# A change to a kernel

A Trainium2 kernel in raw Bass. Each change is traced through the code before it is run; then its result is given, and at the end why.

## The inputs

From the reference program:

~~~python
kernel_name = 'mk_adaln_d1_jaxref_r8_563a82'
_drawn_inputs = setup_inputs
def setup_inputs(seed: int=0):
    np.random.seed(seed)
    _w = jnp.asarray
    def _L0_attn_setup():
        import jax, jax.numpy as jnp
        import numpy as np
        D_HEAD = 64
        MASK_FILL = -1000000.0
        key = jax.random.key(seed)
        ks = jax.random.split(key, 5)
        batch, seq, d_model, n_heads, d_head = (4, 256, 128, 16, D_HEAD)
        bound_qkv = float(np.sqrt(6.0 / (d_model + n_heads * d_head)))
        bound_out = float(np.sqrt(6.0 / (d_head + n_heads * d_model)))
        return {'resid': jax.random.normal(ks[0], (batch, seq, d_model), dtype=jnp.float32), 'W_Q': jax.random.uniform(ks[1], (d_model, n_heads, d_head), jnp.float32, -bound_qkv, bound_qkv), 'W_K': jax.random.uniform(ks[2], (d_model, n_heads, d_head), jnp.float32, -bound_qkv, bound_qkv), 'W_V': jax.random.uniform(ks[3], (d_model, n_heads, d_head), jnp.float32, -bound_qkv, bound_qkv), 'W_out': jax.random.uniform(ks[4], (d_head, n_heads, d_model), jnp.float32, -bound_out, bound_out), 'b_out': jnp.zeros((d_model,), dtype=jnp.float32)}
    _L0_attn_in = _L0_attn_setup()
    def _L0_ffn_setup():
        import jax, jax.numpy as jnp
        import numpy as np
        from jax import lax
        D = 128
        H = 512
        E = 8
        TOPK = 2
        key = jax.random.key(seed)
        ks = jax.random.split(key, 7)
        s = 0.02
        return {'x': jax.random.normal(ks[0], (2, 256, D), dtype=jnp.float32), 'W1': jax.random.normal(ks[1], (E, D, H), dtype=jnp.float32) * s, 'b1': jnp.zeros((E, H), dtype=jnp.float32), 'W2': jax.random.normal(ks[2], (E, H, D), dtype=jnp.float32) * s, 'b2': jnp.zeros((E, D), dtype=jnp.float32), 'Wr': jax.random.normal(ks[3], (D, E), dtype=jnp.float32) * s, 'br': jnp.zeros((E,), dtype=jnp.float32)}
    _L0_ffn_in = _L0_ffn_setup()
    _L0_c = _w((lambda *s: np.random.randn(*s).astype(np.float32) * 0.05)(16, 128))
    _L0_wmod = _w((lambda *s: np.random.randn(*s).astype(np.float32) * 0.05)(128, 6 * 128) * 128 ** (-0.5))
    _d = {'L0_attn_resid': _L0_attn_in['resid'], 'L0_attn_W_Q': _L0_attn_in['W_Q'], 'L0_attn_W_K': _L0_attn_in['W_K'], 'L0_attn_W_V': _L0_attn_in['W_V'], 'L0_attn_W_out': _L0_attn_in['W_out'], 'L0_attn_b_out': _L0_attn_in['b_out'], 'L0_ffn_W1': _L0_ffn_in['W1'], 'L0_ffn_b1': _L0_ffn_in['b1'], 'L0_ffn_W2': _L0_ffn_in['W2'], 'L0_ffn_b2': _L0_ffn_in['b2'], 'L0_ffn_Wr': _L0_ffn_in['Wr'], 'L0_ffn_br': _L0_ffn_in['br'], 'L0_c': _L0_c, 'L0_wmod': _L0_wmod}
    _x0 = _d['L0_attn_resid']
    _d['L0_attn_resid'] = jax.random.normal(jax.random.fold_in(jax.random.key(seed), 1), (16, 512, 128), dtype=_x0.dtype)
    del _x0
    return _d
def setup_inputs(seed=0):
    import zlib
    import numpy as np
    out = dict(_drawn_inputs(seed))
    spreads = {'L0_attn_b_out': (0.0, 0.338),
     'L0_ffn_b1': (0.0, 0.8),
     'L0_ffn_b2': (0.0, 0.487),
     'L0_ffn_br': (0.0, 0.46)}
    factors = {'L0_attn_W_Q': 8.0,
     'L0_attn_W_K': 8.0,
     'L0_attn_W_V': 4.134,
     'L0_attn_W_out': 4.081,
     'L0_ffn_W1': 5.97,
     'L0_ffn_W2': 5.39,
     'L0_ffn_Wr': 3.655}
    for name, (base, spread) in spreads.items():
        noise = np.random.default_rng([zlib.crc32(name.encode()), seed]).standard_normal(out[name].shape)
        drawn = base * np.exp(spread * noise) if base else spread * noise
        out[name] = jnp.asarray(drawn.astype(out[name].dtype))
    for name, factor in factors.items():
        out[name] = (out[name] * factor).astype(out[name].dtype)
    return out
~~~

## The kernel

This version passes the check below. Parts that the changes do not touch are left out, as marked.

~~~python
from contextlib import ExitStack
import concourse.bass as bass
from concourse import mybir
F32 = mybir.dt.float32
F32R = mybir.dt.float32r
ALU = mybir.AluOpType
ACT = mybir.ActivationFunctionType
AX = mybir.AxisListType
ds = bass.ds
P = 128
EPS = 1e-5
NEG = -1e30
# ... lines 13 to 27 left out
def adaln_moe_kernel(nc, resid, W_Q, W_K, W_V, W_out, b_out, W1, b1, W2, b2, Wr, br, c_in, wmod, out):
    B, S, D = resid.shape
    NH, DH = W_Q.shape[1], W_Q.shape[2]
    E, _, H = W1.shape
    NT = S // P
    NP = NH // 2
    HC = H // P
    QK = NH * DH
    SCALE = float(DH) ** -0.5
    assert D == P and S == 512 and DH == 64 and NP == 8 and E == 8 and HC == 4 and B >= 3
    with ExitStack() as ctx:
        def sb(name, shape, dt=F32, at=ctx):
            return at.enter_context(nc.sbuf_tensor(name, shape, dt))
        def sem(name):
            return ctx.enter_context(nc.semaphore(name))
        banks = ctx.enter_context(nc.psum_tensor("banks", [P, 8, 512], F32))
        q_bank, k_bank = banks[:, 0, :], banks[:, 1, :]
        s_banks = [banks[:, 2 + i, :] for i in range(4)]
        z_bank, g_bank = banks[:, 6, :], banks[:, 7, :]
        T_BANK = [g_bank, s_banks[0], z_bank, g_bank, s_banks[1]]
        S_BANK = [s_banks[0:2], s_banks[2:4], [z_bank, g_bank]]
# ... lines 49 to 51 left out
        gate_cols = sb("gate_cols", [P, 2, B])
        bo_gated = sb("bo_gated", [P, B])
        neg_half = sb("neg_half", [P, NT])
        b1_cols = sb("b1_cols", [P, E * HC])
# ... lines 56 to 66 left out
        def wait_alone(engine, semaphore, count):
            engine.wait_ge(semaphore, count)
            engine.nop(nofuse=True)
        def batches(engine, body):
            body(0, True, False)
            with engine.Fori(1, B - 1) as b:
# ... lines 73 to 102 left out
        with ExitStack() as pb:
            def sbb(name, shape, dt=F32):
                return sb(name, shape, dt, pb)
            assert QK == 2 * H and H == S and H == HC * D and 2 * HEAD_COLS == 5 * H
            w1_hi = sbb("w1_hi", [P, E, H], F32R)
            w1_lo = sbb("w1_lo", [P, E, H], F32R)
            w2_hi = sbb("w2_hi", [P, E, HC, D], F32R)
            w2_lo = sbb("w2_lo", [P, E, HC, D], F32R)
            hidden = sbb("hidden", [P, 2, HC, S])
            hid_lo = sbb("hid_lo", [P, 2, HC, S], F32R)
            hid_hi = sbb("hid_hi", [P, 2, HC, S], F32R)
            w_rows = sbb("w_rows", [P, E, S])
            y_w = sbb("y_w", [P, S])
            acc = sbb("acc", [P, S])
# ... lines 117 to 129 left out
            b1_rows = zv[0:E * HC, 1152:1152 + P]
# ... lines 131 to 152 left out
            acc_gated = sa("acc_gated", [P, S])
            y_result = sa("y_result", [P, NT, D])
            y_banks = [banks[:, 4, :], banks[:, 5, :]]
            hT_bank, wT_bank, out_bank = banks[:, 6, :], banks[:, 6, :], banks[:, 6, :]
            logit_bank = banks[:, 7, 0:NT * E]
            def tile_of(x, b, t):
                return x[:, ds(b * NT + t, 1), :].rearrange("p a d -> p (a d)")
            def w_parts(layer, e):
                if layer == 1:
                    return w1_hi[:, e, :], w1_lo[:, e, :]
                return tuple(w[:, e, :, :].rearrange("p c d -> p (c d)") for w in (w2_hi, w2_lo))
            def raw_of(layer, e):
                return w_raw[:, e, :]
# ... lines 166 to 177 stand in the diff
            r_T_ps, r_full, r_hi, r_lo = (sem(f"r_{n}") for n in ("T_ps", "full", "hi", "lo"))
            r_logit_ps, r_shift, r_exp, r_w, r_wT_ps, r_wT = (
                sem(f"r_{n}") for n in ("logit_ps", "shift", "exp", "w", "wT_ps", "wT"))
            w_written = sem("w_written")
            w_laid = [sem(f"w_laid_{e}") for e in range(E)]
            r_chain = sem("r_chain")
            hid_ps, hid, hid_hi_act, hid_hi_dve, hid_lo_ok = (
                sem(n) for n in ("hid_ps", "hid", "hid_hi_act", "hid_hi_dve", "hid_lo_ok"))
            y_ps, y_weighted, y_summed, y_gated, out_ps = (
                sem(n) for n in ("y_ps", "y_weighted", "y_summed", "y_gated", "out_ps"))
            y_out, stored = sem("y_out"), sem("stored")
            half_weighed, half_gated = sem("half_weighed"), sem("half_gated")
# ... lines 190 to 240 left out
            with nc.Block() as block:
                @block.sync
                def _(sp):
# ... lines 244 to 257 left out
                    for e in range(E):
                        sp.dma_start(raw_of(1, e), W1[e]).then_inc(load_expert[0][e], 16)
                    def load_second(e):
                        wait_split(sp, 1, e)
                        sp.dma_start(raw_of(2, e).rearrange("p (c d) -> p c d", c=HC),
                                     W2[e].rearrange("(c p) d -> p c d", p=P)).then_inc(load_expert[1][e], 16)
                    def lay_weights(b, first):
# ... lines 265 to 268 left out
                        for e in range(E):
                            if not first:
                                sp.wait_ge(y_weighted, expert(b - 1, e) + 1)
# ... lines 272 to 294 left out
                def _(pool):
                    def inv_std(b):
                        wait_alone(pool, ln_mv, NT * b + NT)
                        pool.tensor_scalar(var_eps[:, :], meanvar[:, :, 1], EPS, 1.0, ALU.add, ALU.mult)\
# ... lines 299 to 318 left out
                    pool.dma_start(wr_sb[:, :], Wr).then_inc(load_kept, 16)
                    pool.wait_ge(load_kept, 48)
                    def router_inv_std(b):
                        wait_alone(pool, r_mv, NT * b + NT)
                        pool.tensor_scalar(var_eps[:, :], meanvar[:, :, 1], EPS, 1.0, ALU.add, ALU.mult).then_inc(r_eps, 1)
                        pool.wait_ge(r_eps, b + 1)
                        pool.tensor_tensor(rstd[:, :], var_eps[:, :], neg_half[:, :], ALU.pow).then_inc(r_rstd, 1)
                    def summed(b, e):
                        return (E - 1) * b + e
                    def add_expert(b, e):
                        wait_alone(pool, y_weighted, expert(b, e) + 1)
# ... lines 330 to 339 stand in the diff
                                inv_std(b + 1)
                            if p == 2 and last:
                                router_inv_std(0)
                            wait_alone(pool, rden, pair(1, b, p) + 1)
                            for h in range(2):
                                for r in ROW_ORDER:
                                    at, n = ROW_AT[r], (r + 1) * P
                                    part = probs[:, p % 2, h, at:at + n]
                                    pool.tensor_scalar(part, part, rdenom[:, p % 2, 4 * h + r:4 * h + r + 1], 1.0,
# ... lines 349 to 369 stand in the diff
                    def split_product(ps, a, b):
                        pe.matmul(ps, a[0], b[0], start=True, stop=False)
                        pe.matmul(ps, a[1], b[0], start=False, stop=False)
                        return pe.matmul(ps, a[0], b[1], start=False, stop=True)
                    h_cols = (h_hi[:, :], h_lo[:, :])
                    def project_q(b, p):
                        pe.wait_ge(h_rest, b + 1)
                        if not isinstance(b, int) or b > 0 or p > 0:
                            pe.wait_ge(q_lo, pair(1, b, p))
                        cols = slice(p * P, (p + 1) * P)
                        split_product(q_bank, (wq[0][:, cols], wq[1][:, cols]), h_cols).then_inc(qk_ps, 1)
                    def project_k(b, p):
                        if not isinstance(b, int) or b > 0 or p > 0:
                            pe.wait_ge(k_lo, pair(1, b, p))
                        cols = slice(p * P, (p + 1) * P)
                        split_product(k_bank, (wk[0][:, cols], wk[1][:, cols]), h_cols).then_inc(qk_ps, 1)
                    def h_transposes(b):
                        pe.wait_ge(ln_xn, NT * b + NT)
                        for t in range(NT):
                            mm = pe.transpose(s_banks[3][:, t * P:(t + 1) * P], xn[:, t, :], ident[:, :])
# ... lines 390 to 445 left out
                    def values(b, p, n, i):
# ... lines 447 to 450 left out
                        toks, cols = slice(t * P, (t + 1) * P), slice(half * 512, half * 512 + 512)
                        split_product(s_banks[2 + n], (h_hi[:, toks], h_lo[:, toks]),
                                      (wv[0][:, cols], wv[1][:, cols])).then_inc(v_ps, 1)
                    def project_out(b, half, masked):
                        pe.wait_ge(z_done, pair(1, b, 4 * half + 4))
                        pe.wait_ge(s_masked, masked)
                        for p in range(4 * half, 4 * half + 4):
                            begin, end = p == 4 * half, p == 4 * half + 3
                            pe.matmul(s_banks[3], wo[0][:, p, :], z_hi[:, p, :], start=begin, stop=False)
                            pe.matmul(s_banks[3], wo[1][:, p, :], z_hi[:, p, :], start=False, stop=False)
                            mm = pe.matmul(s_banks[3], wo[0][:, p, :], z_lo[:, p, :], start=False, stop=end)
                        mm.then_inc(o_ps, 1)
                    def attention_T(b, masked):
# ... lines 464 to 466 left out
                        for t in range(NT):
                            mm = pe.transpose(s_banks[3][:, t * P:(t + 1) * P], attn_T[:, t * P:(t + 1) * P], ident[:, :])
# ... lines 469 to 484 left out
                    def first_chunk(b, e, c, begin):
                        if not begin:
                            pe.wait_ge(hid, HC * expert(b, e - 1) + c + 1)
                        cols = slice(c * P, (c + 1) * P)
                        pe.matmul(banks[:, c, :], w1_hi[:, e, cols], h_hi[:, :], start=True, stop=False)
                        pe.matmul(banks[:, c, :], w1_lo[:, e, cols], h_hi[:, :], start=False, stop=False)
                        pe.matmul(banks[:, c, :], w1_hi[:, e, cols], h_lo[:, :], start=False, stop=True)\
                            .then_inc(hid_ps, 1)
                    def first_layer(b, e):
                        if e == 0:
                            pe.wait_ge(r_lo, b + 1)
                        for c in range(HC):
                            first_chunk(b, e, c, False)
                    def second_layer(b, e, young):
                        y_bank = y_banks[e % 2]
                        if not young:
                            pe.wait_ge(y_weighted, expert(b, e) - 1)
                        for c in range(HC):
                            pe.wait_ge(hid_lo_ok, HC * expert(b, e) + c + 1)
                            hi, lo = hid_hi[:, e % 2, c, :], hid_lo[:, e % 2, c, :]
                            pe.matmul(y_bank, w2_hi[:, e, c, :], hi, start=(c == 0), stop=False)
                            pe.matmul(y_bank, w2_lo[:, e, c, :], hi, start=False, stop=False)
                            mm = pe.matmul(y_bank, w2_hi[:, e, c, :], lo, start=False, stop=(c == HC - 1))
                        mm.then_inc(y_ps, 1)
                    def sum_T(b):
                        pe.wait_ge(y_gated, b + 1)
                        for t in range(NT):
                            mm = pe.transpose(out_bank[:, t * P:(t + 1) * P], acc_gated[:, t * P:(t + 1) * P],
                                              ident[:, :])
                        mm.then_inc(out_ps, 1)
                    def body(b, first, last):
                        if not first:
                            values(b - 1, NP - 1, 0, 8)
                        for p in range(NP):
# ... lines 519 to 567 left out
                            if p == 5 and last:
                                pe.wait_ge(s_masked, pair(8, b, p) + 8)
                                norm_T(0, s_banks[3])
                            if p == 7 and last:
                                pe.wait_ge(s_masked, pair(8, b, p) + 8)
                                router_logits(0, s_banks[2])
# ... lines 574 to 594 left out
                    for j in range(6):
                        mm = pe.matmul(s_banks[0][:, j * B:(j + 1) * B], wmod_sb[:, j * D:(j + 1) * D], silu_c,
# ... lines 597 to 604 left out
                    pe.transpose(g_bank[:, B:B + E * HC], b1_rows, ident[0:E * HC, 0:E * HC])
# ... lines 606 to 623 left out
                    weights_T(0, s_banks[2])
# ... lines 625 to 649 left out
                            if not last and e == 3:
                                if not first:
                                    pe.wait_ge(y_out, b)
                                norm_T(b + 1)
                            if not last and e == 4:
                                router_logits(b + 1)
                            if not last and e == 6:
                                weights_T(b + 1)
                            if first and e == E - 1:
                                wait_split(pe, 2, E - 1)
                    batches(pe, experts)
# ... lines 661 to 667 stand in the diff
                            mm.then_inc(out_ps, 1)
                @block.scalar
                def _(act):
                    def h_evac(b):
                        act.wait_ge(lnT_ps, b + 1)
                        if not isinstance(b, int) or b > 0:
                            act.wait_ge(h_rest, b)
                        act.activation(hf[:, :], s_banks[3], ACT.Identity, bias=mod_cols[:, 0, ds(b, 1)],
                                       scale=mod_cols[:, 1, ds(b, 1)]).then_inc(h_full, 1)
                    def round_q(b, p, reused):
                        act.wait_ge(qk_ps, pair(2, b, p) + 1)
# ... lines 679 to 706 left out
                    def half_out(b):
# ... lines 708 to 710 left out
                        act.activation(o_part[:, :], s_banks[3], ACT.Identity, bias=bo_gated[:, ds(b, 1)],
                                       scale=gate_cols[:, 0, ds(b, 1)]).then_inc(o_half, 1)
                    def values_out(b, n, i):
                        cols = slice((i // 4) % 2 * 512, (i // 4) % 2 * 512 + 512)
                        act.wait_ge(v_ps, 8 * b + i + 1)
                        act.activation(v_sb[:, i % 4, cols], s_banks[2 + n], ACT.Copy).then_inc(v_done, 1)
                    def round_weights(i):
                        (hi, lo), raw, load = flat_w[i], (raw_w + [raw_wo])[i], load_w[i]
                        begin = P if i < 2 else 0
                        act.wait_ge(load, 32 if i == 3 else 16)
                        act.activation(hi[:, begin:QK], raw[:, begin:QK], ACT.Copy).then_inc(w_rounded, 1)
                    def round_first(i):
                        (hi, lo), raw = flat_w[i], raw_w[i]
                        act.wait_ge(load_w[i], 16)
                        act.activation(hi[:, 0:P], raw[:, 0:P], ACT.Copy).then_inc(first_rounded, 1)
                    act.wait_ge(c_ok, 1)
                    act.activation(e_c, c_cols, ACT.Exp, scale=-1.0).then_inc(exp_c, 1)
                    round_first(0)
                    act.wait_ge(mod_ok, 1)
                    h_evac(0)
                    round_h(0)
                    round_first(1)
                    round_weights(0)
                    round_weights(1)
# ... lines 735 to 740 stand in the diff
                            act.wait_ge(r_lo, b)
                        else:
                            act.wait_ge(h_rest, B)
                        act.activation(hf[:, :], bank, ACT.Identity, bias=mod_cols[:, 3, ds(b, 1)],
                                       scale=mod_cols[:, 4, ds(b, 1)]).then_inc(r_full, 1)
                    def logit_exp(b):
                        act.wait_ge(r_shift, b + 1)
                        act.activation(expd[:, :, :], shifted[:, :, :], ACT.Exp).then_inc(r_exp, 1)
                    def router_round_h(b):
                        act.wait_ge(r_full, b + 1)
                        if not isinstance(b, int) or b > 0:
                            act.wait_ge(hid_ps, HC * expert(b, 0))
# ... lines 753 to 755 left out
                    def weights_out(b, bank=wT_bank):
                        act.wait_ge(r_wT_ps, b + 1)
                        if not isinstance(b, int) or b > 0:
                            act.wait_ge(w_written, 16 * b)
                        act.activation(w_T[:, :], bank[0:NT * E, 0:P], ACT.Copy).then_inc(r_wT, 1)
                    def gate_sum(b):
                        act.wait_ge(y_summed, (E - 1) * (b + 1))
                        if not isinstance(b, int) or b > 0:
                            act.wait_ge(out_ps, b)
                        act.activation(acc_gated[:, :], acc[:, :], ACT.Identity,
                                       scale=gate_cols[:, 1, ds(b, 1)]).then_inc(y_gated, 1)
                    def round_w(layer, e):
                        act.wait_ge(load_expert[layer - 1][e], 16)
                        act.activation(w_parts(layer, e)[0], raw_of(layer, e), ACT.Copy).then_inc(w_hi_ok, 1)
                    def hidden_chunk(b, e, c, young):
                        act.wait_ge(hid_ps, HC * expert(b, e) + c + 1)
                        if not young:
                            act.wait_ge(hid_lo_ok, HC * expert(b, e - 2) + c + 1)
                        act.activation(hidden[:, e % 2, c, :], banks[:, c, :], ACT.Gelu,
                                       bias=b1_cols[:, e * HC + c:e * HC + c + 1]).then_inc(hid, 1)
                    def round_chunk(b, e, c, young):
                        act.wait_ge(hid, HC * expert(b, e) + c + 1)
                        if not young:
                            act.wait_ge(y_ps, expert(b, e - 1))
                        act.activation(hid_hi[:, e % 2, c, :], hidden[:, e % 2, c, :], ACT.Copy).then_inc(hid_hi_act, 1)
                    def body(b, first, last):
                        for p in range(NP):
# ... lines 783 to 801 left out
                            if not has_next:
                                round_w(1, 0)
                                round_w(1, 1)
# ... lines 805 to 813 left out
                                h_evac(b + 1)
                            if p == 5 and last:
                                router_h_evac(0, s_banks[3])
                            if p == 6 and not last:
                                round_h(b + 1)
                            if p == 6 and last:
                                router_round_h(0)
                            if len(now) > 1:
                                values_out(b, 1, now[-2])
                            if now:
                                values_out(b, 0, now[-1])
# ... lines 825 to 832 stand in the diff
                    round_z(B - 1, NP - 2)
                    logit_exp(0)
# ... lines 835 to 849 stand in the diff
                            young = first and e < 2
                            if first and e == 0:
                                continue
                            if first:
                                round_w(2, e)
                            hidden_chunk(b, e, 0, young)
                            if e == 4 and not last:
                                router_h_evac(b + 1)
                            if e == 7 and not last:
                                weights_out(b + 1)
                            hidden_chunk(b, e, 1, young)
                            round_chunk(b, e, 0, young)
                            hidden_chunk(b, e, 2, young)
                            if e == 7 and not last:
                                router_round_h(b + 1)
                            round_chunk(b, e, 1, young)
                            hidden_chunk(b, e, 3, young)
                            if e == 1 and not first:
                                gate_sum(b - 1)
# ... lines 869 to 875 stand in the diff
                @block.vector
                def _(dve):
                    def ln_stats(b):
                        dve.wait_ge(x_in, 16 * b + 16)
                        for t in range(NT):
                            dve.bn_stats(stats[:, t, :], x_all[:, ds(b * NT + t, 1), :].rearrange("p a d -> p (a d)"))\
                                .then_inc(ln_stat, 1)
                        for t in range(NT):
                            wait_alone(dve, ln_stat, NT * b + t + 1)
                            dve.bn_aggr(meanvar[:, t, :], stats[:, t, :]).then_inc(ln_mv, 1)
                    def ln_apply(b, tiles=range(NT)):
# ... lines 887 to 889 left out
                        for t in tiles:
                            dve.tensor_scalar(xn[:, t, :], x_all[:, ds(b * NT + t, 1), :].rearrange("p a d -> p (a d)"),
                                              meanvar[:, t, 0:1], rstd[:, t:t + 1], ALU.subtract, ALU.mult)\
                                .then_inc(ln_xn, 1)
                    def rest_h(b):
                        dve.wait_ge(h_rounded, b + 1)
                        dve.tensor_tensor(h_lo[:, :], hf[:, :], h_hi[:, :].bitcast(F32), ALU.subtract).then_inc(h_rest, 1)
                    def rest_q(b, p):
                        dve.wait_ge(q_hi, pair(1, b, p) + 1)
                        dve.tensor_tensor(q_lo2[:, p % 2, :], q_bank, q_hi2[:, p % 2, :].bitcast(F32),
                                          ALU.subtract).then_inc(q_lo, 1)
                    def rest_k(b, p):
                        dve.wait_ge(k_hi, pair(1, b, p) + 1)
                        dve.tensor_tensor(k_lo2[:, p % 2, :], k_bank, k_hi2[:, p % 2, :].bitcast(F32),
                                          ALU.subtract).then_inc(k_lo, 1)
# ... lines 905 to 914 left out
                    def mask_and_max(b, p, h, u):
                        wait_alone(dve, s_ps, pair(3, b, p) + (2, 3, 1)[u])
                        for r in UNITS[u]:
                            at, n, col = ROW_AT[r], (r + 1) * P, ROW_IN_BANK[r]
                            dve.tensor_tensor_reduce(out=probs[:, p % 2, h, at:at + n],
                                                     in0=S_BANK[u][h][:, col:col + n],
                                                     in1=mask_w[:, 512 - n:512], scale=-SCALE, scalar=BIG,
                                                     op0=ALU.add, op1=ALU.min,
# ... lines 923 to 927 left out
                    def rest_z(b, p):
                        dve.wait_ge(z_rounded, pair(1, b, p) + 1)
                        dve.tensor_tensor(z_lo[:, p, :], z_bank, z_hi[:, p, :].bitcast(F32), ALU.subtract)\
                            .then_inc(z_done, 1)
                    def gate_attention(b):
# ... lines 933 to 936 left out
                        dve.scalar_tensor_tensor(out=attn_T[:, :], in0=s_banks[3], scalar=gate_cols[:, 0, ds(b, 1)],
                                                 in1=o_part[:, :], op0=ALU.mult, op1=ALU.add).then_inc(o_gated, 1)
                    def add_attention(b):
                        dve.wait_ge(oT_ps, b + 1)
                        xs = x_all[:, ds(b * NT, NT), :]
                        dve.tensor_tensor(xs, s_banks[3].rearrange("p (t d) -> p t d", t=NT), xs, ALU.add)\
# ... lines 943 to 952 left out
                    def split_weights(i):
                        (hi, lo), raw = flat_w[i], (raw_w + [raw_wo])[i]
                        begin = P if i < 2 else 0
                        dve.wait_ge(w_rounded, i + 1)
                        dve.tensor_tensor(lo[:, begin:QK], raw[:, begin:QK], hi[:, begin:QK].bitcast(F32), ALU.subtract)\
                            .then_inc(w_split, 1)
                    def split_first(i):
                        (hi, lo), raw = flat_w[i], raw_w[i]
                        dve.wait_ge(first_rounded, i + 1)
                        dve.tensor_tensor(lo[:, 0:P], raw[:, 0:P], hi[:, 0:P].bitcast(F32), ALU.subtract)\
                            .then_inc(first_split, 1)
                    def gate(g):
                        raw, sign, mag = mod_cols[:, (2, 5)[g], :], g_sign[g], g_mag[g]
                        link_alone(dve.tensor_scalar(sign, raw, 0.0, 2.0, ALU.is_ge, ALU.mult))
                        link_alone(dve.tensor_scalar(sign, sign, 1.0, None, ALU.subtract))
                        link_alone(dve.tensor_tensor(mag, raw, sign, ALU.mult))
                        dve.scalar_tensor_tensor(out=gate_cols[:, g, :], in0=mag, scalar=GATE_MIN, in1=sign,
                                                 op0=ALU.max, op1=ALU.mult).then_inc(gates_ok, 1)
                    def gate_bias():
                        dve.wait_ge(gates_ok, 1)
                        dve.wait_ge(load_kept, 48)
                        link(dve.tensor_scalar(bo_gated[:, :], gate_cols[:, 0, :], bo_col[:, :], None, ALU.mult))
# ... lines 975 to 977 left out
                    link(dve.tensor_scalar(e1_c, e_c, 1.0, None, ALU.add))
                    link(dve.reciprocal(sig_c, e1_c))
                    dve.wait_ge(c_ok, 1)
                    dve.tensor_tensor(silu_c, c_cols, sig_c, ALU.mult).then_inc(silu_ok, 1)
                    ln_stats(0)
                    ln_apply(0)
                    dve.wait_ge(mod_ps, 1)
                    link(dve.tensor_copy(mod_cols[:, :, :].rearrange("p j b -> p (j b)"), s_banks[0][:, 0:6 * B]))
                    link(dve.tensor_scalar(mod_cols[:, 4, :], mod_cols[:, 4, :], 1.0, None, ALU.add))
                    dve.tensor_scalar(mod_cols[:, 1, :], mod_cols[:, 1, :], 1.0, None, ALU.add).then_inc(mod_ok, 1)
                    split_first(0)
                    rest_h(0)
                    split_first(1)
                    split_weights(0)
                    rest_q(0, 0)
                    rest_k(0, 0)
                    split_weights(1)
# ... lines 995 to 1000 stand in the diff
                        links[0] += 1
                        ins.then_inc(r_chain, 1)
                        wait_alone(dve, r_chain, CHAIN * b + links[0])
                    def norm_stats(b):
                        links[0] = 0
                        if isinstance(b, int) and b == 0:
                            dve.wait_ge(x_mid, 1)
                        for t in range(NT):
                            dve.bn_stats(stats[:, t, :], tile_of(x_all, b, t)).then_inc(r_stat, 1)
                        for t in range(NT):
                            wait_alone(dve, r_stat, NT * b + t + 1)
                            dve.bn_aggr(meanvar[:, t, :], stats[:, t, :]).then_inc(r_mv, 1)
                    def norm_rows(b, tiles=range(NT)):
# ... lines 1014 to 1016 left out
                        for t in tiles:
                            dve.tensor_scalar(xn[:, t, :], tile_of(x_all, b, t), meanvar[:, t, 0:1], rstd[:, t:t + 1],
                                              ALU.subtract, ALU.mult).then_inc(r_xn, 1)
                    def router_rest_h(b):
                        dve.wait_ge(r_hi, b + 1)
                        dve.tensor_tensor(h_lo[:, :], hf[:, :], h_hi[:, :].bitcast(F32), ALU.subtract)\
                            .then_inc(r_lo, 1)
                    def choose(b, bank=logit_bank):
                        dve.wait_ge(r_logit_ps, b + 1)
                        router_link(b, dve.tensor_tensor(logits[:, :, :], bank.rearrange("p (t e) -> p t e", t=NT),
                                                  br_b[:, :].unsqueeze(1).broadcast_to([P, NT, E]), ALU.add))
                        for t in range(NT):
                            router_link(b, dve.max(out=top[:, t, :], in_=logits[:, t, :]))
                        dve.tensor_tensor(shifted[:, :, :], logits[:, :, :],
                                          top[:, :, 0:1].broadcast_to([P, NT, E]), ALU.subtract).then_inc(r_shift, 1)
                        router_link(b, dve.tensor_tensor(chosen[:, :, :], logits[:, :, :],
                                                  top[:, :, 1:2].broadcast_to([P, NT, E]), ALU.is_ge))
                    def weights(b):
                        dve.wait_ge(r_exp, b + 1)
                        router_link(b, dve.tensor_tensor(kept[:, :, :], expd[:, :, :], chosen[:, :, :], ALU.mult))
                        router_link(b, dve.tensor_reduce(w_sum[:, :], kept[:, :, :], AX.X, ALU.add))
                        router_link(b, dve.reciprocal(w_rsum[:, :], w_sum[:, :]))
                        rsum = w_rsum[:, :].unsqueeze(2).broadcast_to([P, NT, E])
                        dve.tensor_tensor(w_now[:, :, :], kept[:, :, :], rsum, ALU.mult).then_inc(r_w, 1)
                        assert links[0] == CHAIN
                    def split_expert(layer, e):
                        hi, lo = w_parts(layer, e)
                        wait_rounded(dve, layer, e)
                        dve.tensor_tensor(lo, raw_of(layer, e), hi.bitcast(F32), ALU.subtract).then_inc(w_split_dve, 1)
                    def rest_chunk(b, e, c, young):
                        hi, full = hid_hi[:, e % 2, c, :], hidden[:, e % 2, c, :]
                        if c < 2:
                            dve.wait_ge(hid_hi_act, 2 * expert(b, e) + c + 1)
                        else:
                            dve.wait_ge(hid, HC * expert(b, e) + c + 1)
                            if not young:
                                dve.wait_ge(y_ps, expert(b, e - 1))
                            dve.tensor_copy(hi, full).then_inc(hid_hi_dve, 1)
                            dve.wait_ge(hid_hi_dve, 2 * expert(b, e) + c - 1)
                        dve.tensor_tensor(hid_lo[:, e % 2, c, :], full, hi.bitcast(F32), ALU.subtract)\
                            .then_inc(hid_lo_ok, 1)
                    def weigh_expert(b, e, begin):
                        dve.wait_ge(y_ps, expert(b, e) + 1)
                        dve.wait_ge(w_laid[e], 16 * (b + 1))
                        if e == 0 and not begin:
                            dve.wait_ge(y_gated, b)
                        if e > 1:
                            dve.wait_ge(y_summed, (E - 1) * b + e - 1)
                        dve.scalar_tensor_tensor(out=acc[:, :] if e == 0 else y_w[:, :], in0=y_banks[e % 2],
                                                 scalar=b2_cols[:, e:e + 1], in1=w_rows[:, e, :],
                                                 op0=ALU.add, op1=ALU.mult).then_inc(y_weighted, 1)
                    def finish(b, begin):
# ... lines 1069 to 1071 left out
                        dve.tensor_tensor(y_result[:, :, :], out_bank.rearrange("p (t d) -> p t d", t=NT),
                                          x_all[:, ds(b * NT, NT), :], ALU.add).then_inc(y_out, 1)
                    def body(b, first, last):
                        for p in range(NP):
# ... lines 1076 to 1091 left out
                            if p == 2 and last:
                                norm_stats(0)
                            if p in (3, 4) and last:
                                norm_rows(0, (2 * p - 6, 2 * p - 5))
                            if p in (3, 4) and not last:
                                ln_apply(b + 1, (2 * p - 6, 2 * p - 5))
                            if not begin:
                                evac_T(*prev, 0, first and p == 1)
                            if not early:
                                rest_z(*two_before(b, p))
                            if has_next:
                                rest_q(*nxt)
# ... lines 1104 to 1110 stand in the diff
                            if not begin:
                                evac_T(*prev, 2, False)
                                evac_T(*prev, 4, False)
                            if p == 4 and not first:
                                add_attention(b - 1)
                            if p == 6 and not last:
                                rest_h(b + 1)
                            if p == 6 and last:
# ... lines 1119 to 1150 stand in the diff
                                    router_rest_h(b + 1)
                                if first and e == 1 and c == 2:
                                    add_attention(end)
                                if not (first and e == 0):
                                    rest_chunk(b, e, c, young)
                            if e > 0:
                                weigh_expert(b, e - 1, first and e == 1)
                            elif not first:
                                weigh_expert(b - 1, E - 1, False)
                            if not last and e == 1:
                                norm_stats(b + 1)
                            if not last and e == 2:
                                norm_rows(b + 1)
                            if e == 2 and not first:
                                finish(b - 1, isinstance(b, int) and b == 1)
                            if not last and e == 4:
                                choose(b + 1)
# ... lines 1168 to 1186 stand in the diff
                        dve.wait_ge(out_ps, B + half)
                        dve.tensor_tensor(y_result[:, 2 * half:2 * half + 2, :],
                                          banks[:, 6 + half, 0:2 * P].rearrange("p (t d) -> p t d", t=2),
                                          x_all[:, (B - 1) * NT + 2 * half:(B - 1) * NT + 2 * half + 2, :], ALU.add)\
                            .then_inc(y_out, 1)
_INS = ["L0_attn_resid", "L0_attn_W_Q", "L0_attn_W_K", "L0_attn_W_V", "L0_attn_W_out", "L0_attn_b_out",
        "L0_ffn_W1", "L0_ffn_b1", "L0_ffn_W2", "L0_ffn_b2", "L0_ffn_Wr", "L0_ffn_br", "L0_c", "L0_wmod"]
def kernel(**inputs):
    import numpy as _np
    import concourse.bacc as _bacc
    from concourse import mybir as _mybir
    from concourse.bass_utils import run_bass_kernel_spmd as _run
# ... lines 1199 to 1209 left out
~~~

## The check

Each version is built for the chip and then run in the instruction-level simulator with its race detector on. The run must end, and the outputs must be finite and agree with the reference within bounds. A version can fail by a data race, a semaphore race, a deadlock, NaN or inf, wrong values, a read of memory that it has not written, or a refusal by the build. The simulator fills memory that was never written with NaN and refuses most reads of bytes that still belong to an earlier tile. The race detector takes semaphore waits and drains, with what follows from them, as order. Queue order serves between TensorE's matmuls and transposes, except in the row-tile case below; on another engine it does not order a compute instruction's write after an earlier compute instruction's read, whatever the distance. It also counts as data races, when nothing orders them, two engines on one PSUM bank and 32-partition quadrant, reads included; two matmuls from different row tiles of one tiling mode into one bank and quadrant; and two Pool instructions in which different Q7 cores both read or both write the same 16 partitions, the cores being counted from each operand's start partition. A wait on an engine's compute instruction covers its earlier compute instructions. Most reads of SBUF or PSUM bytes last written under another tensor's name are refused, padding included.

## Change 1, to the kernel above

~~~diff
--- before.py
+++ after.py
@@ -166,12 +166,9 @@
             def expert(b, e):
                 return E * b + e
             load_expert = [[sem(f"load_w{layer}_{e}") for e in range(E)] for layer in (1, 2)]
-            w_hi_ok, w_split_dve, w_split_pool = sem("w_hi_ok"), sem("w_split_dve"), sem("w_split_pool")
+            w_hi_ok, w_split_dve = sem("w_hi_ok"), sem("w_split_dve")
             def wait_split(engine, layer, e):
-                if layer == 1:
-                    engine.wait_ge(w_split_dve if e < HC else w_split_pool, e % HC + 1)
-                else:
-                    engine.wait_ge(w_split_dve if e < 2 else w_split_pool, HC + 1 + (e if e < 2 else e - 2))
+                engine.wait_ge(w_split_dve, E * (layer - 1) + e + 1)
             def wait_rounded(engine, layer, e):
                 engine.wait_ge(w_hi_ok, E * (layer - 1) + e + 1)
             r_stat, r_mv, r_eps, r_rstd, r_xn = (sem(f"r_{n}") for n in ("stat", "mv", "eps", "rstd", "xn"))
@@ -330,10 +327,6 @@
                         if e > 1:
                             wait_alone(pool, y_summed, summed(b, e - 1))
                         pool.tensor_tensor(acc[:, :], acc[:, :], y_w[:, :], ALU.add).then_inc(y_summed, 1)
-                    def split_expert(layer, e):
-                        hi, lo = w_parts(layer, e)
-                        wait_rounded(pool, layer, e)
-                        pool.tensor_tensor(lo, raw_of(layer, e), hi.bitcast(F32), ALU.subtract).then_inc(w_split_pool, 1)
                     def body(b, first, last):
                         for p in range(NP):
                             if p == 2 and not last:
@@ -349,21 +342,15 @@
                                                        ALU.mult, ALU.mult)\
                                         .then_inc(p_norm, 1)
                     batches(pool, body)
-                    for e in range(HC, E):
-                        split_expert(1, e)
                     def experts(b, first, last):
                         if not first:
                             add_expert(b - 1, E - 1)
                         if not last:
                             router_inv_std(b + 1)
                         if first:
-                            split_expert(2, 2)
-                            split_expert(2, 3)
                             pool.wait_ge(oT_ps, B)
-                        for e in range(1, E - 1):
+                        for e in range(1, E - 2 if last else E - 1):
                             add_expert(b, e)
-                            if first and e < HC + 1:
-                                split_expert(2, e + 3)
                     batches(pool, experts)
                 @block.tensor
                 def _(pe):
@@ -661,7 +648,7 @@
                     second_layer(B - 1, E - 1, False)
                     for t in range(NT):
                         if t % 2 == 0:
-                            pe.wait_ge(half_gated, t // 2 + 1)
+                            pe.wait_ge(half_gated, t // 2 + 2)
                         mm = pe.transpose(banks[:, 6 + t // 2, t % 2 * P:(t % 2 + 1) * P], acc_gated[:, t * P:(t + 1) * P],
                                           ident[:, :])
                         if t % 2 == 1:
@@ -735,6 +722,7 @@
                     round_q(0, 0, False)
                     round_k(0, 0)
                     round_weights(2)
+                    round_weights(3)
                     def router_h_evac(b, bank=hT_bank):
                         act.wait_ge(r_T_ps, b + 1)
                         if not isinstance(b, int) or b > 0:
@@ -825,8 +813,6 @@
                             exponentials(b, p, 1, 1, [0])
                             if p == 6:
                                 half_out(b)
-                            if first and p == 2:
-                                round_weights(3)
                     batches(act, body)
                     for e in range(2, 7):
                         round_w(1, e)
@@ -835,15 +821,15 @@
                     evac_T(B - 1, NP - 1, 1, False)
                     round_w(1, 7)
                     evac_T(B - 1, NP - 1, 3, False)
-                    weights_out(0, s_banks[2])
-                    round_w(2, 0)
                     hidden_chunk(0, 0, 0, True)
                     hidden_chunk(0, 0, 1, True)
+                    weights_out(0, s_banks[2])
                     round_z(B - 1, NP - 1)
+                    round_chunk(0, 0, 0, True)
                     hidden_chunk(0, 0, 2, True)
-                    round_chunk(0, 0, 0, True)
+                    round_chunk(0, 0, 1, True)
                     hidden_chunk(0, 0, 3, True)
-                    round_chunk(0, 0, 1, True)
+                    round_w(2, 0)
                     act.wait_ge(o_ps, 2 * B)
                     def experts(b, first, last):
                         for e in range(E):
@@ -869,7 +855,7 @@
                             if e == 5 and not last:
                                 logit_exp(b + 1)
                     batches(act, experts)
-                    act.wait_ge(y_summed, (E - 1) * B - 1)
+                    act.wait_ge(y_summed, (E - 1) * B - 2)
                     act.wait_ge(out_ps, B - 1)
                     act.activation(acc_gated[:, :], acc[:, :], ACT.Identity,
                                    scale=gate_cols[:, 1, B - 1:B]).then_inc(y_gated, 1)
@@ -995,6 +981,7 @@
                     dve.wait_ge(b_ps, 1)
                     dve.tensor_copy(b1_cols[:, :], g_bank[:, B:B + E * HC])
                     dve.tensor_copy(b2_cols[:, :], g_bank[:, 64:64 + E]).then_inc(b_ok, 1)
+                    split_weights(2)
                     CHAIN = 5 + NT
                     links = [0]
                     def router_link(b, ins):
@@ -1104,7 +1091,7 @@
                             if has_next:
                                 rest_k(*nxt)
                             if begin:
-                                split_weights(2)
+                                split_weights(3)
                             if not has_next:
                                 split_expert(1, 0)
                                 split_expert(1, 1)
@@ -1119,32 +1106,32 @@
                                 router_rest_h(0)
                             if p == 2 and not first:
                                 gate_attention(b - 1)
-                            if first and p == 2:
-                                split_weights(3)
-                            if first and p in (3, 4):
-                                gate(p - 3)
+                            if first and p in (2, 5):
+                                gate(p // 3)
                             if first and p == 5:
                                 gate_bias()
                     batches(dve, body)
                     end = B - 1
                     invert_sums(end, NP - 1)
                     choose(0, s_banks[2][:, 0:NT * E])
+                    split_expert(1, 2)
                     evac_T(end, NP - 1, 0, False)
                     rest_z(end, NP - 2)
+                    split_expert(1, 3)
                     evac_T(end, NP - 1, 2, False)
                     evac_T(end, NP - 1, 4, False)
                     weights(0)
-                    split_expert(1, 2)
-                    split_expert(1, 3)
+                    for e in range(4, E):
+                        split_expert(1, e)
                     rest_z(end, NP - 1)
-                    split_expert(2, 0)
                     for c in range(HC):
                         rest_chunk(0, 0, c, True)
+                    split_expert(2, 0)
                     gate_attention(end)
                     def experts(b, first, last):
                         for e in range(E):
                             young = first and e < 2
-                            if first and e == 1:
+                            if first and e > 0:
                                 split_expert(2, e)
                             for c in range(HC):
                                 if e == 7 and c == 1 and not last:
@@ -1168,19 +1155,22 @@
                             if not last and e == 5:
                                 weights(b + 1)
                     batches(dve, experts)
+                    dve.wait_ge(y_gated, B)
+                    dve.wait_ge(y_weighted, expert(B - 1, E - 2) + 1)
+                    dve.scalar_tensor_tensor(out=acc_gated[:, :], in0=y_w[:, :], scalar=gate_cols[:, 1, B - 1:B],
+                                             in1=acc_gated[:, :], op0=ALU.mult, op1=ALU.add).then_inc(half_gated, 1)
                     dve.wait_ge(y_ps, expert(B - 1, E - 1) + 1)
                     dve.wait_ge(w_laid[E - 1], 16 * B)
-                    dve.wait_ge(y_summed, (E - 1) * B - 1)
                     for half in range(2):
                         cols = slice(half * 2 * P, (half + 1) * 2 * P)
-                        dve.scalar_tensor_tensor(out=y_w[:, cols], in0=y_banks[(E - 1) % 2][:, cols],
+                        dve.scalar_tensor_tensor(out=acc[:, cols], in0=y_banks[(E - 1) % 2][:, cols],
                                                  scalar=b2_cols[:, E - 1:E], in1=w_rows[:, E - 1, cols],
                                                  op0=ALU.add, op1=ALU.mult).then_inc(half_weighed, 1)
-                    dve.wait_ge(y_gated, B)
+                    dve.wait_ge(half_gated, 1)
                     for half in range(2):
                         cols = slice(half * 2 * P, (half + 1) * 2 * P)
                         dve.wait_ge(half_weighed, half + 1)
-                        dve.scalar_tensor_tensor(out=acc_gated[:, cols], in0=y_w[:, cols], scalar=gate_cols[:, 1, B - 1:B],
+                        dve.scalar_tensor_tensor(out=acc_gated[:, cols], in0=acc[:, cols], scalar=gate_cols[:, 1, B - 1:B],
                                                  in1=acc_gated[:, cols], op0=ALU.mult, op1=ALU.add).then_inc(half_gated, 1)
                     dve.wait_ge(stored, 16 * (B - 1))
                     for half in range(2):
~~~

### Trace

1. Hunks in order.
   - `w_split_pool` goes; `wait_split` becomes one count on `w_split_dve`.
   - Pool loses `split_expert` and, in the last batch, `add_expert(b, 6)`.
   - PE's final transposes wait for `half_gated` 2 and 3.
   - ACT runs `round_weights(3)` before the batches and no longer at p == 2.
   - ACT's bridge to the experts moves `weights_out(0, ...)` behind two hidden chunks, interleaves the round chunks differently, and puts `round_w(2, 0)` last.
   - ACT's last gate waits for `y_summed` 7B-2.
   - DVE moves `split_weights(2)` before the batches and `split_weights(3)` to `begin`. `gate` moves to p 2 and 5. DVE takes all the expert splits.
   - DVE's tail reads `y_w` for expert 6, writes expert 7 into `acc`, and makes three `half_gated` increments.

2. Does the single split count name the right expert? DVE order is (1,0), (1,1) in the last pair, then (1,2), (1,3), (1,4) to (1,7), (2,0), then `if first and e > 0: split_expert(2, e)`, giving (2,1) to (2,7). The counts are 1 to 16. `E * (layer - 1) + e + 1` gives 1 for (1,0), 8 for (1,7), 9 for (2,0) and 16 for (2,7). Each matches, and one engine makes every increment.

3. Does ACT's `w_hi_ok` keep the same order? Rounds are (1,0), (1,1), (1,2) to (1,6), (1,7), (2,0), then `round_w(2, e)` for e 1 to 7. `wait_rounded` asks for 8(layer-1)+e+1, which agrees.

4. Can DVE stall on splits 4 to 7? They follow `weights(0)`, which needs `r_exp`. ACT issues `logit_exp(0)` before its bridge. Split (1,7) needs `round_w(1, 7)`, which sits behind `evac_T(B - 1, NP - 1, 1, False)` and ahead of every hidden chunk. DVE's own even evacuations come before its wait. Nothing printed makes ACT's round of (1,7) depend on splits 4 to 7 or on `rest_z(end, NP - 1)`. No cycle shows.

5. W2 into `w_raw[:, e, :]`: `load_second` does `wait_split(sp, 1, e)`. The split is the last reader of the W1 raw bytes, and it waited for ACT's round, so both readers are covered. `round_w(2, 0)` on ACT needs this load, which needs only split count 1. DVE reaches split (2,0) after `rest_chunk(0, 0, c)` for four chunks. ACT's two round chunks and four hidden chunks come before `round_w(2, 0)`, so DVE can finish its rest chunks first. No wait runs backwards.

6. Bank 4 is the sharp one: `weights_out(0, s_banks[2])` reads bank 4, and `second_layer(0, 0, True)` writes `y_banks[0]`, also bank 4. A young call has no wait on `y_weighted`. It does wait for `hid_lo_ok` 1. DVE's `rest_chunk(0,0,0)` increments that after `hid_hi_act` 1, which comes from ACT's `round_chunk(0, 0, 0, True)`. That instruction still stands after `weights_out` in the new order. A wait on an engine's compute instruction covers its earlier compute instructions, so the read is ordered.

7. Can moving `weights_out` behind chunks 0 and 1 deadlock? The chunks need `hid_ps` 1 and 2 from PE, in banks 0 and 1. PE prints `weights_T(0, s_banks[2])` near there; it needs `r_w`, which DVE gives in `weights(0)`. The exact place of PE's first chunks is left out. Neither order makes PE need `r_wT` before those chunks in the printed lines; `weights_out` waits only on `r_wT_ps`.

8. Chunk rounding: `round_chunk(0, 0, 1, True)` waits for `hid` 2, already incremented by hidden chunk 1. `hid_hi_act` 1 and 2 keep their meaning; DVE's copies for c 2 and 3 wait for `hid` 3 and 4.

9. First-batch experts: at e, ACT issues `round_w(2, e)` ahead of `hidden_chunk(0, e, 0)`, and DVE splits ahead of `rest_chunk(0, e, 0)`. DVE split (2,7) follows `weigh_expert(0, 5)`, needing `y_ps` 6. PE's waits on layer 2 in the loop are partly left out. The printed one, `wait_split(pe, 2, E - 1)`, comes at e == 7. DVE's split (2,7) depends on nothing from the following PE batch, so no cycle is seen.

10. Attention weights: `w_rounded` runs 1 to 4 in index order and `split_weights(i)` waits for i+1. DVE splits 0, 1, 2, 3 in order. `round_weights(3)` waits for `load_w[3]` at 32 before ACT's batches. The lines that issue that load are left out. If they wait on earlier splits, 0 and 1 need nothing from ACT beyond `round_weights(1)`, and split 2 needs only rounding 3 and `b_ps`. Where `raw_wo` lies is left out too.

11. Gates: `p // 3` gives 0 at p == 2 and 1 at p == 5. `gate_bias()` follows at p == 5, waits for `gates_ok` 1, and `gate(0)` supplied it. The order of chain links stays gate 0, gate 1, bias. `half_out(0)` runs at p == 6. `g_sign` and `g_mag` are defined in left-out lines, so an alias with storage filled by p == 5 cannot be checked.

12. The earlier splits (1,2) and (1,3), now before `evac_T` and `rest_z`, write `w1_lo`. They follow `choose(0)`, whose `r_logit_ps` wait covers earlier PE work. Any sharing with attention storage is in left-out lines.

13. Last-batch sums, for B = 16: before it Pool finishes batch 14, then `add_expert(14, 7)` brings `y_summed` to 105. Experts 1 to 5 bring 110. ACT waits for 7·16-2 = 110, so `acc` holds experts 0 to 5. `weigh_expert(15, 6)` waits for 105+5 = 110, so Pool's last read of `y_w` is over. Nobody waits for 111 or 112 now: the old DVE wait is deleted and `gate_sum` reaches only b = 14, which is 105.

14. DVE tail: `y_gated` 16 means `acc_gated` is written and `acc` read. `y_weighted` must reach expert(15, 6)+1 = 127, which DVE itself supplied. The update adds gated expert 6, half_gated 1. Expert 7 then overwrites `acc`. Pool's earlier accesses are ordered by `y_summed` to ACT to `y_gated`, and ACT's read by `y_gated`. `dve.wait_ge(half_gated, 1)` closes the same-engine write then read of `acc_gated`; `half_weighed` closes `acc`. The value is gate·(sum 0..5) + gate·y6 + gate·y7, the same sum.

15. PE: t = 0 waits for 2, t = 2 for 3, exactly the two half updates. All three increments come from DVE in order. `out_ps` counts B+half stay. The DVE operands carry one PSUM tensor input at most, and new ones lie wholly in SBUF from partition 0.

16. Weighing: counts, bank 4 and the final accumulation all close. The riskiest new access is the overwrite of `acc` by expert 7, closed by `dve.wait_ge(y_gated, B)`. What remains are aliases of gate temporaries and weight storage in unprinted lines. The forecast is that this version passes.

Verdict before the run: it passes the check (chance of passing: 80 in 100).

### Result

The version passed the check. It also gave the right result on a Trainium2 chip.

## Why change 1 passed

A near version failed with a data race:

~~~text
RaceCondition: Single-core race (core 0)
WRITE(y_w) without proper synchronization with prior op READ(y_w) which is DVE instruction #4519, but this WRITE is only synchronized with DVE instructions through #4518.
[cut]
~~~

From that version to this one:

~~~diff
--- before.py
+++ after.py
@@ -1164,5 +1164,5 @@
                     for half in range(2):
                         cols = slice(half * 2 * P, (half + 1) * 2 * P)
-                        dve.scalar_tensor_tensor(out=y_w[:, cols], in0=y_banks[(E - 1) % 2][:, cols],
+                        dve.scalar_tensor_tensor(out=acc[:, cols], in0=y_banks[(E - 1) % 2][:, cols],
                                                  scalar=b2_cols[:, E - 1:E], in1=w_rows[:, E - 1, cols],
                                                  op0=ALU.add, op1=ALU.mult).then_inc(half_weighed, 1)
@@ -1171,5 +1171,5 @@
                         cols = slice(half * 2 * P, (half + 1) * 2 * P)
                         dve.wait_ge(half_weighed, half + 1)
-                        dve.scalar_tensor_tensor(out=acc_gated[:, cols], in0=y_w[:, cols], scalar=gate_cols[:, 1, B - 1:B],
+                        dve.scalar_tensor_tensor(out=acc_gated[:, cols], in0=acc[:, cols], scalar=gate_cols[:, 1, B - 1:B],
                                                  in1=acc_gated[:, cols], op0=ALU.mult, op1=ALU.add).then_inc(half_gated, 1)
                     dve.wait_ge(stored, 16 * (B - 1))
~~~

The easiest place to break is DVE's tail. The first update reads all of `y_w` (expert 6) into `acc_gated`. Expert 7 is then weighed before `dve.wait_ge(half_gated, 1)`, with only the `y_ps` and `w_laid` waits between.

The near version weighed expert 7 into `y_w`. Its message names a write of `y_w` against a prior read, DVE #4519, with order only through #4518. #4519 is likely the first update, and #4518 likely the weighing of expert 6, which the `y_weighted` wait covers. The check's stated rule decides it: on DVE, queue order does not order a write after an earlier read.

This version writes `out=acc[:, cols]`, which the first update does not touch. The earlier users of `acc` are finished: ACT waits for `(E - 1) * B - 2` = 110, the count after Pool adds expert 5 of the last batch. Pool no longer adds expert 6. ACT then reads `acc` and raises `y_gated`, and `dve.wait_ge(y_gated, B)` stands before the overwrite. `half_gated` 1 orders the two updates of `acc_gated`, `half_weighed` orders each read of `acc`, and PE waits for 2 and 3. The sum still holds all eight experts.

The trace in hindsight. The forecast was right. Steps 13 and 14 decided it: 105, 110, 127 and the `half_gated` counts recount correctly, and `dve.wait_ge(y_gated, B)` does close the overwrite of `acc`. They do not ask what reusing `y_w` would have done, which is the near version's fault.

Step 12 is false in part: "(1,2) and (1,3), now before `evac_T` and `rest_z`". Split (1,3) stands after `evac_T(end, NP - 1, 0, False)` and `rest_z(end, NP - 2)`; only (1,2) precedes them.

Step 10 is also false where it says that splits 0 and 1 "need nothing from ACT beyond `round_weights(1)`". DVE issues `rest_q(0, 0)` and `rest_k(0, 0)` ahead of `split_weights(1)`, and they wait for `q_hi` and `k_hi`. ACT's `round_q(0, 0, False)` and `round_k(0, 0)` come after `round_weights(1)` but ahead of `round_weights(2)` and `round_weights(3)`, so this adds no cycle.

Steps 7, 9, 10, 11 and 12 rested partly on left-out lines: PE's order, the load of `wo`, and storage aliases. The pass settles these doubts for the check, and the correct chip result agrees.

To carry over. When a tail splits a weighted sum into several DVE updates, check each destination against the preceding DVE read of that buffer. Without a wait or an explicit drain that covers the read, queue order does not satisfy the check, so the write needs another buffer whose last users are already waited for.
